# A change to a kernel

A Trainium2 kernel in raw Bass. Each change is traced through the code before it is run; then its result is given, and at the end why.

## The kernel

This version passes the check below. Parts that the changes do not touch are left out, as marked.

~~~python
import concourse.bass as bass
from concourse import mybir
from contextlib import ExitStack
P = 128
def build(nc, a, out):
    fp32 = mybir.dt.float32
    i32 = mybir.dt.int32
    f16 = mybir.dt.float16
    b16 = mybir.dt.bfloat16
    f8 = mybir.dt.float8e3
    ALU = mybir.AluOpType
    ACT = mybir.ActivationFunctionType
# ... lines 13 to 15 left out
    E, DE = a["edge_attr_64"].shape
    NB = -(-N // P)
    NP = NB * P
    NTAIL = N - (NB - 1) * P
    J = 17
    GE = P * J
    NG = -(-E // GE)
    PTAIL = (E - (NG - 1) * GE) // J
    assert PTAIL * J == E - (NG - 1) * GE
    NT = NG * J
    PADNODE = NP - 1
    QB = 7
    NQ = NB // QB
    QN = QB * P
# ... lines 30 to 33 left out
    WIN = P + 2 * MARGIN
# ... lines 35 to 39 left out
    WD = 5
    NW = N // WD
    assert NW * WD == N
    SUBW = 50
    SD_ = WD * SUBW
    NS_ = NW // SUBW
    assert NS_ * SUBW == NW
    WG = -(-NW // P)
# ... lines 48 to 65 left out
    REP = 4
    HC4 = -(-NB * WD // REP) * REP
# ... lines 68 to 71 left out
    UNITS = [(2 * u, min(2 * u + 2, NS_)) for u in range(-(-NS_ // 2))]
    NU = len(UNITS)
    PIECES = NB // QB
    RING = 4
    PCS = NU * PIECES
    LASTP = 7
    ALL = PCS * LASTP
    TAIL = 8
    BE = [(SD_ * s1) // P for _, s1 in UNITS[:-1]] + [NB]
    MOST = max(b - a_ for a_, b in zip([0] + BE, BE)) * P
# ... lines 82 to 96 left out
    with ExitStack() as ctx:
        def sb(name, shape, dt=fp32):
            return ctx.enter_context(nc.sbuf_tensor(name, shape, dt))
        def sem(name):
            return ctx.enter_context(nc.semaphore(name))
        XN = sb("XN", [P, NP])
        HN = sb("HN", [P, NP])
        HR = sb("HR", [P, NP])
        AGN = sb("AGN", [P, NP])
        AT = sb("AT", [P, NP])
        TB = sb("TB", [P, NP])
        RBW = sb("RBW", [P, WG * P * WD])
        RB = RBW[:, 0:NP]
        S5 = sb("S5", [P, 2 * SD_ * QB // 2])
# ... lines 111 to 115 left out
        srcI = sb("srcI", [P, NT], i32)
# ... lines 117 to 122 left out
        WT = sb("WT", [P, 6, P])
        WN = sb("WN", [P, 5, P])
        We2 = sb("We2", [P, P])
        BC = sb("BC", [P, 4])
        BR = sb("BR", [P, 7, P])
        CN = sb("CN", [P, NB])
# ... lines 129 to 140 left out
        HL = [AGN, HN]
# ... lines 142 to 147 left out
        me = sb("me", [P, 1], i32)
        SC = sb("SC", [P, 8, 2])
        iot = sb("iot", [P, WIN], f16)
        I16 = sb("I16", [P, P], f16)
        O16 = sb("O16", [P, P], f16)
        U16 = O16
        valid = sb("valid", [P, J])
        fl = sb("fl", [P, 6])
        fs = sb("fs", [P, 6])
        flag = sb("flag", [P, 1], i32)
        gwin = S5[:, 400:400 + NT]
# ... lines 159 to 165 stand in the diff
        lane = sb("lane", [P, 1])
        CN16 = sb("CN16", [P, NB + 1], f16)[:, 0:NB]
        vw = sb("vw", [P, WG])
        cw = sb("cw", [P, WG])
        iw = sb("iw", [P, WG])
        rowA = sb("rowA", [P, WG], i32)
        stI = sb("stI", [P, WG], i32)
        CW = sb("CW", [P, WG, WD])
        o = 0
        srcK = AT[:, o:o + KJ].bitcast(i32)
        dstK = AT[:, o + KJ:o + 2 * KJ].bitcast(i32)
        KP = AT[:, o + 2 * KJ:o + 3 * KJ].bitcast(i32)
        smpI = AT[0:1, o + 3 * KJ:o + 3 * KJ + NR].bitcast(i32)
        smpF = AT[0:1, o + 3 * KJ + NR:o + 3 * KJ + 2 * NR]
        junk = TB[:, 0:WG * NR]
        NWS = WG * P
        KW, LI, HI_, DI = (AT[:, k * NWS:(k + 1) * NWS].bitcast(i32) for k in range(4))
        o = 46 * P
        shI = AT[:, o + (4 + WD) * WG:o + (5 + WD) * WG].bitcast(i32)
        cd = AT[:, o:o + 2 * WG].rearrange("p (k g) -> p k g", k=2)
        cI = AT[:, o + 2 * WG:o + 4 * WG].bitcast(i32).rearrange("p (k g) -> p k g", k=2)
        cD = AT[:, o + 4 * WG:o + (4 + WD) * WG].bitcast(i32).rearrange("p (k g) -> p k g", k=WD)
        LF, CF, VF = (AT[:, k * NWS:(k + 1) * NWS] for k in range(1, 4))
        D5, *PJ = (RBW[:, k * NWS:(k + 1) * NWS] for k in range(2, 5))
# ... lines 190 to 195 stand in the diff
        TS = [TB[:, k * MOST:(k + 1) * MOST] for k in range(2)]
        o = 2 * MOST
        LW = J * P // 2
        EWD = J * DE
        OWD = (WIN + (J - 1) * REACH) // 2
        T14 = o + J * WIN
        TT = [[t[:, z + k * MOST:z + (k + 1) * MOST] for k in range(2)] for t, z in ((TB, T14), (AT, o))]
# ... lines 203 to 216 stand in the diff
        NRM, NRT, BND = (TB[:, z + 16 * k:z + 16 * k + 16] for k in range(3))
        LKS = [(0, 10), (10, J)]
# ... lines 219 to 228 stand in the diff
        def reach(j):
            return slice(0, WIN) if j == 0 else slice(PARTS[PART[j]][2], PARTS[PART[j]][2] + REACH)
        def hot_row(g, j):
            z = WIN + (j - 1) * REACH
            return OHW[g % 2][:, 0:WIN] if j == 0 else OHW[g % 2][:, z:z + REACH]
        PS = ctx.enter_context(nc.psum_tensor("PS", [P, 4096], fp32))
        TW = PS[:, 0:3072].rearrange("p (t c) -> p t c", c=256)
        AG2 = [PS[:, 3072:3072 + SD_], PS[:, 3584:3584 + SD_]]
        SMP = PS[:, 2048:2048 + NR]
        CH = PS[:, 3584:4096]
        LTP = PS[:, 3072:3584].bitcast(f16)
        LKP = [PS[:, 512 * (5 + k):512 * (5 + k) + (j1 - j0) * NB].rearrange("p (j b) -> p j b", b=NB)
               for k, (j0, j1) in enumerate(LKS)]
        SPARE = [PS[:, 3072:3584], PS[:, 3584:4096]]
        SM = PS[:, 3072:3073]
        AGB = [PS[:, 512 * k:512 * k + 2 * SD_] for k in range(3)]
# ... lines 245 to 252 stand in the diff
        s_idx = sem("indices_loaded")
        s_pad = sem("pads_set")
        s_wt = sem("weights_transposed")
        s_x = sem("x_loaded")
# ... lines 257 to 274 left out
        s_at = sem("AT_ready")
        s_hid0, s_tb0, s_y0 = sem("hidden_0"), sem("hidden_relu_0"), sem("rows_0")
        s_yb0, s_var0, s_sd0, s_nr0 = (sem(n) for n in ("rows_read_0", "variance_0", "deviation_0", "factors_0"))
        s_hid, s_tb, s_y, s_yfree = sem("hidden"), sem("TB_ready"), sem("rows"), sem("rows_read")
# ... lines 279 to 299 left out
        s_al = [sem(f"adjacency_loaded_{k}") for k in range(RING)]
        s_af = [sem(f"adjacency_free_{k}") for k in range(RING)]
# ... lines 302 to 308 left out
        s_oht, s_lk, s_lkf = sem("lanes_hot"), sem("counts_looked_up"), sem("lookup_free")
        s_nsp, s_nsq, s_ns = sem("source_counts_ready"), sem("source_roots_ready"), sem("source_factors_ready")
        s_ahl, s_eam, s_eae = sem("edge_split"), sem("edges_summed"), sem("edge_sums_added")
        s_scale = sem("scale_ready")
        s_res = sem("residual_ready")
        s_row = sem("bias_rows_ready")
        s_aes, s_ahi = sem("edge_features_scaled"), sem("edge_high_ready")
# ... lines 316 to 332 stand in the diff
        def idx(p, u):
            return NU * (p - 1) + u
        def ats(p, u):
            return NS_ + idx(p, u) + 1
        def splits(p, u):
            return 2 * NQ + idx(p, u) + 1
        def late(p, u):
            return NU * (p - 4) + u + 1
        def normed(p, u):
            return NU * {4: 0, 5: 1, 7: 2}[p] + u + 1
        def made(p, u):
            return NU * {1: 0, 2: 1, 3: 2, 4: 3, 6: 4}[p] + u + 1
# ... lines 345 to 348 left out
            return (b1 - b0) * P
        def node_cols(u):
            b0, b1 = blocks(u)
            return slice(b0 * P, b1 * P)
# ... lines 353 to 359 stand in the diff
        def unit_cols(u):
            return SD_ * UNITS[u][0], SD_ * UNITS[u][1]
        def slot_turns(m):
            return len(range(m, PCS, RING))
        TURN_AT = {170: 2, 184: 4, 220: 6, 234: 8}
        WEIGHT_AT = {270: (0, 4), 286: (4, 6)}
        assert WA == 2 and WG == 10
        def own(lo_, hi_):
            out_ = []
            for b in range(lo_ // P, min(-(-hi_ // P), NB)):
                lo, hi = max(P * b, lo_), min(P * b + P, hi_)
                if lo < hi:
                    out_.append((b, lo - P * b, lo - lo_, hi - lo))
# ... lines 373 to 390 left out
        flags = {}
# ... lines 392 to 395 left out
        def _(sp):
# ... lines 397 to 406 left out
            for k, w in enumerate(["L1_gnn_W1", "L1_gnn_W2", "L1_gnn_W3", "L1_gnn_W4", "L2_gnn_Wn"]):
                sp.dma_start(WN[:, k, :], a[w][:, :]).then_inc(s_w, 16)
            for k in range(2):
                sp.dma_start(We2[DE * k:DE * k + DE, :], a["L2_gnn_We"][:, :]).then_inc(s_w, 16)
            with nc.allow_non_contiguous_dma(reason="a bias of 128 words on partitions"):
                for k, b in enumerate(["L0_gnn_b1", "L1_gnn_b1", "L1_gnn_b2", "L1_gnn_b3"]):
                    sp.dma_start(BC[:, k:k + 1], a[b].rearrange("(p o) -> p o", o=1)).then_inc(s_w, 16)
# ... lines 414 to 417 left out
            for t, name in ((srcI, "src"), (dstI, "dst")):
                v = t[:, :].rearrange("p (g j) -> p g j", j=J)
                whole = a[name][0:(NG - 1) * GE].rearrange("(g e) -> g e", e=GE)
                for j0, w, _ in PARTS:
                    sp.dma_start(v[:, 0:NG - 1, j0:j0 + w],
                                 whole[:, P * j0:P * (j0 + w)].rearrange("g (p j) -> p g j", j=w)).then_inc(s_idx, 16)
                    e0 = (NG - 1) * GE + PTAIL * j0
                    sp.dma_start(v[0:PTAIL, NG - 1, j0:j0 + w], a[name][e0:e0 + PTAIL * w].rearrange("(p j) -> p j", j=w)).then_inc(s_idx, 16)
# ... lines 426 to 429 left out
            for s in range(NS_):
                if s == 5:
                    sp.wait_ge(s_cr, 1)
                    with nc.allow_non_contiguous_dma(reason="a word of each node"):
                        sp.dma_start(cnt_d.rearrange("(g p d) -> p g d", p=P, d=WD), CW[:, :, :]).then_inc(s_cv, 16)
                        sp.wait_ge(s_cv, 16)
                        sp.dma_start(CN[:, :], cnt_d[0:NP].rearrange("(b p) -> p b", p=P)).then_inc(s_cn, 16)
# ... lines 437 to 465 left out
            def general(p):
                h = blk(HR if p else XN)
                if p:
                    sp.wait_ge(s_gh, p)
                tables(p, h, h if p in SELF else zero)
                sp.wait_ge(*scattered(p, NT))
                if p == 0:
                    sp.wait_ge(s_split, NQ)
                if p == 4:
                    sp.dma_start(blk(HL[0]), rows(Ed)).then_inc(s_agn, 16)
                    sp.wait_ge(s_ax, 2 * NQ)
                sp.dma_start(blk(HL[p % 2]), rows(Gd)).then_inc(s_agn, 16)
                sp.wait_ge(s_agn, 16 * (p + 1 + (p >= 4)))
            sp.wait_ge(s_oh, NW // WB)
            for k in range(3):
                sp.wait_ge(s_aw[k], 16 * len(range(k, NS_, 3)))
            with sp.If(flags["sp"]):
                tables("cnt", ones[:, :].unsqueeze(1).to_broadcast(flat), zero)
                sp.wait_ge(*scattered("cnt", NT))
                with nc.allow_non_contiguous_dma(reason="one word of each row"):
                    sp.dma_start(CN[:, :], rows(Gd)[:, :, 0]).then_inc(s_cn2, 16)
# ... lines 487 to 490 left out
                tables("attr", blk(HN), zero)
                attr_tiles()
                sp.wait_ge(*scattered("attr", NT))
                sp.dma_start(Ed[:, :], Gd[:, :]).then_inc(s_dv2, 16)
                sp.wait_ge(s_dv2, 32)
                for p in range(LASTP + 1):
                    general(p)
            with sp.Else():
# ... lines 499 to 505 stand in the diff
                        sp.wait_ge(s_at, ats(3, NU - 1))
                        for k in range(2):
                            sp.wait_ge(s_ew[k], 16 * len(range(k, NG, 2)))
                        sp.dma_start(RB, Wd[:, MARGIN:MARGIN + NP]).then_inc(s_ewl, 16)
                    sp.wait_ge(s_af[m], slot_turns(m) * (p - 1) + i // RING + 1)
                    c_ = SD_ * QB
                    sp.dma_start(SLOTS[m][:, 0:(s1 - s0) * c_].rearrange("p (s c) -> p s c", c=c_),
                                 Ad[s0:s1].rearrange("s p c -> p s c")[:, :, j * c_:(j + 1) * c_]).then_inc(s_al[m], 16)
            sp.wait_ge(s_out, 16 * (NU + 1))
        @block.gpsimd
        def _(pool):
# ... lines 517 to 575 left out
            def general(p):
                pool.wait_ge(s_tab, 32 * (PASSES.index(p) + 1))
                def tile(g, j, t, n):
                    pool.wait_ge(s_stage, NT * PASSES.index(p) + t + 1)
                    pool.sem_inc(s_scrap, 1)
                    g_.indirect_dma_start(out=msg, out_offset=None, in_=Hd[:, :],
                                          in_offset=bass.IndirectOffsetOnAxis(ap=si[:, 0:1], axis=0)).then_inc(s_g[p], 16)
                    g_.indirect_dma_start(out=old, out_offset=None, in_=Gd[:, :],
                                          in_offset=bass.IndirectOffsetOnAxis(ap=di[:, 0:1], axis=0)).then_inc(s_old[p], 16)
                    pool.wait_ge(s_new, NT * PASSES.index(p) + t + 1)
                    pool.sem_inc(s_scrap, 1)
                    g_.indirect_dma_start(out=Gd[:, :], out_offset=bass.IndirectOffsetOnAxis(ap=xi[:, 0:1], axis=0),
                                          in_=new, in_offset=None, bounds_check=NP - 1,
                                          oob_is_err=False).then_inc(scattered(p, 0)[0], 16)
                tiles(pool, tile)
# ... lines 591 to 595 left out
            def bias_1():
                pool.wait_ge(s_split, 2 * NQ)
                residual_bias(1)
            def bias_5():
                pool.wait_ge(s_split, splits(5, NU - 1))
                pool.wait_ge(s_tb, idx(5, NU - 1) + 1)
                residual_bias(5)
            with pool.If(flags["pool"]):
                pool.wait_ge(s_un, NS_)
# ... lines 605 to 614 left out
            with pool.Else():
                def weighted(g):
                    e3 = AE[g % 2].rearrange("p (j f) -> p j f", j=J)
                    pool.wait_ge(s_aem, g + 1)
                    g_.tensor_tensor(e3, e3, NS[:, g * J:(g + 1) * J].unsqueeze(2).to_broadcast([P, J, DE]), ALU.mult).then_inc(s_aes, 1)
# ... lines 620 to 625 left out
        def _(dve):
# ... lines 627 to 780 left out
            def plus_one(loaded, plus):
                dve.wait_ge(loaded, 16)
                v.tensor_scalar(c1[:, :], CN[:, :], 1.0, None, ALU.add).then_inc(plus, 1)
# ... lines 784 to 800 left out
            def last_windows(s):
# ... lines 802 to 804 left out
                dve.wait_ge(s_cm, SUBW * (s + 1))
# ... lines 806 to 817 left out
            for t in range(NW):
# ... lines 819 to 824 left out
                if t in range(12, 12 + 4 * NQ, 4):
# ... lines 826 to 831 left out
                    strays((t - 260) // 6)
                if t == 6 * SUBW + 10:
                    v.tensor_scalar(LOI, srcI[:, :], P - 1, None, ALU.bitwise_and)
                    dve.drain()
# ... lines 836 to 841 stand in the diff
                    if (t + WB - 1) // (2 * P) > (t - 1) // (2 * P):
                        dve.wait_ge(s_ct, (t + WB - 1) // (2 * P) + 1)
                    if t >= WB * RINGS:
                        dve.wait_ge(s_cm, t - WB * (RINGS - 1))
                    hots_of(t)
                if t == 6 * SUBW:
# ... lines 848 to 864 left out
            def general(p):
                def tile(g, j, t, n):
                    m = NT * PASSES.index(p) + t + 1
                    v.tensor_copy(si[:, :], srcI[:, ds(t, 1)])
                    v.tensor_copy(di[:, :], dstI[:, ds(t, 1)])
                    v.tensor_scalar(Dg, ident[:, :], dstF[:, ds(t, 1)], None, ALU.mult).then_inc(s_stage, 1)
                    dve.wait_ge(s_bc, m)
                    v.tensor_scalar(M, PB, dstF[:, ds(t, 1)], None, ALU.is_equal)
                    dve.drain()
                    v.tensor_tensor_reduce(out=ML, in0=M, in1=low, scale=1.0, scalar=0.0,
                                           op0=ALU.mult, op1=ALU.add, accum_out=cl[:, :])
                    dve.drain()
                    v.tensor_scalar(far[:, :], cl[:, :], 0.5, FAR, ALU.is_gt, ALU.mult)
                    dve.drain()
                    dve.wait_ge(s_g[p], 16 * (t + 1))
                    if p == "attr":
                        v.tensor_tensor(xi[:, :], far[:, :], dstF[:, ds(t, 1)], ALU.add)
                        dve.wait_ge(s_attr, 16 * (t + 1))
                        v.tensor_tensor(msg, msg, at, ALU.mult).then_inc(s_m, 1)
                        dve.drain().then_inc(s_held, 1)
                    else:
                        v.tensor_tensor(xi[:, :], far[:, :], dstF[:, ds(t, 1)], ALU.add).then_inc(s_m, 1)
                    dve.wait_ge(s_cmb, m)
                    dve.sem_inc(s_scrap, 1)
                    dve.wait_ge(s_old[p], 16 * (t + 1))
                    v.tensor_tensor(new, PC, old, ALU.add).then_inc(s_new, 1)
                    dve.wait_ge(*scattered(p, t + 1))
                    dve.sem_inc(s_scrap, 1)
                tiles(dve, tile)
            with dve.If(flags["dve"]):
# ... lines 895 to 900 left out
                v.tensor_copy(blk(HN), dinv[:, :].unsqueeze(2).to_broadcast([P, NB, P])).then_inc(s_deg2, 1)
# ... lines 902 to 904 left out
                for q in range(NQ):
                    cols = slice(q * QN, (q + 1) * QN)
                    dve.wait_ge(s_ax, q + 1)
                    v.tensor_copy(AT[:, cols], PS[:, 0:QN]).then_inc(s_axf, 1)
# ... lines 909 to 911 left out
            def bias(k, n):
                return BR[:, k, :].unsqueeze(1).to_broadcast([P, n, P])
            def rows_0(q):
                cols = slice(q * QN, (q + 1) * QN)
                y = Y0[q % 2]
                dve.wait_ge(s_y0, q + 1)
                v.tensor_tensor(three(y), three(y), bias(0, QB), ALU.add)
                dve.drain()
                v.scalar_tensor_tensor(out=XN[:, cols], in0=y, scalar=0.0, in1=XN[:, cols], op0=ALU.max, op1=ALU.add).then_inc(s_yb0, 1)
# ... lines 921 to 936 left out
            def low_0(q):
                for b in range(q * QB, (q + 1) * QB):
                    cols = slice(b * P, (b + 1) * P)
                    if b == q * QB:
                        dve.wait_ge(s_hi, NQ + q + 1)
# ... lines 942 to 944 left out
            dve.wait_ge(s_aw[0], 16 * len(range(0, NS_, 3)))
# ... lines 946 to 983 left out
            def sums_read(p, u):
                if not (p == 1 and u == 0):
                    p_, u_ = (p, u - 1) if u else (p - 1, NU - 1)
                    if p_ == 1:
                        dve.wait_ge(s_hid, u_ + 1)
                    elif p_ in (2, 3):
                        dve.wait_ge(s_tb, idx(p_, u_) + 1)
# ... lines 991 to 997 stand in the diff
                    dve.wait_ge(s_tb, idx(p - 1, NU - 1) + 1)
                b0, b1 = blocks(u)
                c0, c1_ = unit_cols(u)
                cut = min(b1 * P, c1_)
                y = bank(p, u)
                if u == NU - 1:
                    v.memset(AS[u % 2][:, cut - b0 * P:(b1 - b0) * P], 0.0)
                for lo, hi, to in ((c0, cut, AS[u % 2][:, c0 - b0 * P:cut - b0 * P]), (cut, c1_, AS[(u + 1) % 2][:, 0:c1_ - cut])):
                    if lo < hi and p in (1, 2, 3):
                        last = v.scalar_tensor_tensor(out=to, in0=y[:, lo - c0:hi - c0], scalar=SC[:, p, 1:2], in1=RB[:, lo:hi],
                                                      op0=ALU.mult, op1=ALU.mult)
                    elif lo < hi and p > 5:
                        last = v.scalar_tensor_tensor(out=to, in0=y[:, lo - c0:hi - c0], scalar=SC[:, p, 1:2], in1=TB[:, lo:hi],
                                                      op0=ALU.mult, op1=ALU.subtract)
                    elif lo < hi:
                        last = v.tensor_scalar(to, y[:, lo - c0:hi - c0], SC[:, p, 1:2], None, ALU.mult)
                last.then_inc(s_at, 1)
            def general_sums(p, u):
                dve.wait_ge(s_agg, idx(p, u) + 1)
                sums_read(p, u)
                n = slot_cols(u)
                if p in (1, 2, 3):
                    v.tensor_tensor(AS[u % 2][:, 0:n], wide(p, u)[:, 0:n], RB[:, node_cols(u)], ALU.mult).then_inc(s_at, 1)
                else:
                    v.tensor_copy(AS[u % 2][:, 0:n], wide(p, u)[:, 0:n]).then_inc(s_at, 1)
            def next_rows(p, u):
                n = slot_cols(u)
                dve.wait_ge(s_y, idx(p, u) + 1)
                v.tensor_tensor(three(temp(p, u)), three(Y[:, 0:n]), spread(dinv, u), ALU.mult).then_inc(s_t, 1)
# ... lines 1027 to 1029 left out
            def leave(p, u):
                b0, b1 = blocks(u)
                n = b1 - b0
                dve.wait_ge(s_y, idx(p, u) + 1)
# ... lines 1034 to 1061 left out
            def second(p, u):
# ... lines 1063 to 1066 left out
                v.tensor_tensor(three(t), three(x2), bias(3, n), ALU.add).then_inc(s_x2f, 1)
# ... lines 1068 to 1074 left out
            def neighbours(p, u):
# ... lines 1076 to 1078 left out
                dve.wait_ge(s_y, idx(6, u) + 1)
# ... lines 1080 to 1102 left out
            def hot(g):
                dve.wait_ge(s_bl[g % 2], 16 * (g // 2 + 1))
                if g >= 2:
                    dve.wait_ge(s_lk, 2 * (g - 1))
                v.tensor_scalar(OHT[g % 2], BL[g % 2], lane[:, 0:1], None, ALU.is_equal).then_inc(s_oht, 1)
# ... lines 1108 to 1119 stand in the diff
            def bound(g):
                dve.wait_ge(s_ael[g % 2], 16 * len(PARTS) * (g // 2 + 1))
                v.tensor_reduce(mxe[:, g % 2:g % 2 + 1], AE[g % 2], axis=AX, op=ALU.max, apply_absolute_value=True).then_inc(s_aem, 1)
            def scale(g):
# ... lines 1124 to 1126 left out
                v.tensor_scalar(mie[:, :], mce[:, :].bitcast(i32), 0x7F800000, None, ALU.bitwise_and)
                dve.drain()
                v.tensor_scalar(SCE[:, g % 2, 0:1].bitcast(i32), mie[:, :], -1.0, float((254 + CENTRE) << 23), ALU.mult, ALU.add)
                v.tensor_scalar(SCE[:, g % 2, 1:2].bitcast(i32), mie[:, :], float(-(CENTRE << 23)), None, ALU.add)
# ... lines 1131 to 1160 left out
            with dve.If(flags["dve"]):
                for p in range(1, LASTP + 1):
# ... lines 1163 to 1172 left out
                    general(p)
                    for u in range(NU):
                        general_sums(p, u)
                        rows_read(p, u)
                        if p in LAG["norm"]:
                            normalise(p, u)
                        if p == 4:
                            second(p, u)
# ... lines 1181 to 1202 stand in the diff
                    if n in LOOK_AT:
                        degrees(LOOK_AT[n])
                        if LOOK_AT[n] == NG - 1:
                            v.tensor_scalar(NS, NS, 1.0, None, ALU.add).then_inc(s_nsp, 1)
                    if n == LP[-1] + 1:
                        dve.wait_ge(s_nsq, 1)
                        v.reciprocal(NS, NS).then_inc(s_ns, 1)
                    if n == PCS:
                        bound(0)
                        bound(1)
                    if n == PCS + 6:
# ... lines 1214 to 1226 left out
        def _(act):
# ... lines 1228 to 1238 left out
            for q in range(NQ):
                if q == 3:
                    act.wait_ge(s_ltp, 1)
                    c.copy(V4[0][:, 0:WA * P, :], PS[:, 0:WA * P].unsqueeze(2).to_broadcast([P, WA * P, REP])).then_inc(s_ct, 1)
                cols = slice(q * QN, (q + 1) * QN)
                c.activation(HI[0][:, cols], XN[:, cols], ACT.Copy, scale=SC[:, 0, 0:1]).then_inc(s_hi, 1)
            def sub_sums(s):
                act.wait_ge(s_un, s + 1)
                c.activation(AT[:, SD_ * s:SD_ * (s + 1)], AG2[s % 2], ACT.Copy, scale=SC[:, 0, 1:2]).then_inc(s_at, 1)
            for s in range(NS_):
# ... lines 1249 to 1252 left out
                for k, (i0, i1) in enumerate(EV[:NEA]):
# ... lines 1254 to 1262 left out
                    for t in range(SUBW * s + i0, SUBW * s + i1):
# ... lines 1264 to 1270 left out
                        if t in WEIGHT_AT:
                            k0, k1 = WEIGHT_AT[t]
                            act.wait_ge(s_wt, k1)
                            c.copy(WT[:, k0:k1, :].rearrange("p k f -> p (k f)"), SPARE[s % 2][:, 0:(k1 - k0) * P]).then_inc(s_wtc, k1 - k0)
                    m = NEV * s + k
                    b = 4 * (m % 3)
                    act.wait_ge(s_cm, SUBW * s + i1)
# ... lines 1278 to 1281 left out
            act.wait_ge(s_aw[2], 16 * len(range(2, NS_, 3)))
# ... lines 1283 to 1286 left out
            def relu_0(q):
                act.wait_ge(s_hid0, q + 1)
                if q >= 2:
                    act.wait_ge(s_y0, q - 1)
                for h in range(2):
                    last = c.activation(TB[:, (q % 2) * QN + h * UN:(q % 2) * QN + (h + 1) * UN], X0[h], ACT.Relu, bias=BC[:, 0:1])
                last.then_inc(s_tb0, 1)
# ... lines 1294 to 1314 left out
            def squares():
                c.activation(Q[:, 0:4 * P], WN[:, 1:5, :].rearrange("p k f -> p (k f)"), ACT.Square)
                c.activation(Q[:, 4 * P:5 * P], WN[:, 0, :], ACT.Square)
                c.activation(Q[:, 5 * P:7 * P], WT[:, 2:4, :].rearrange("p k f -> p (k f)"), ACT.Square)
                c.activation(Q[:, 7 * P:7 * P + 3], BC[:, 1:4], ACT.Square)
# ... lines 1320 to 1323 left out
            def hidden(p, u):
                n = slot_cols(u)
                if p == 1:
                    act.wait_ge(s_hid, u + 1)
                else:
# ... lines 1329 to 1335 stand in the diff
                c.activation(SD[:, b0:b1], VE[:, b0:b1], ACT.Sqrt).then_inc(s_sd, 1)
            def turned(p, u):
                n = slot_cols(u)
                act.wait_ge(s_z, late(p, u))
                if p == 4:
                    if u >= 2:
                        act.wait_ge(s_x2, u - 1)
                    else:
                        act.wait_ge(s_y, idx(3, NU - 1) + 1)
                    c.copy(TS[u % 2][:, 0:n], Z[:, 0:n]).then_inc(s_tb, 1)
                else:
                    if p == 5 and u == 0:
                        act.wait_ge(s_x2, NU)
                        act.wait_ge(s_split, splits(4, NU - 1))
                    if p == 6:
                        act.wait_ge(s_y, idx(6, u) + 1)
                    c.copy(TB[:, node_cols(u)], Z[:, 0:n]).then_inc(s_tb, 1)
# ... lines 1353 to 1368 left out
            def lanes(g):
                if g >= 2:
                    act.wait_ge(s_oht, g - 1)
                act.dma_start(BL[g % 2], lo_d.rearrange("r p -> (r p)")[g * J * P:(g + 1) * J * P].partition_broadcast(P)).then_inc(s_bl[g % 2], 16)
# ... lines 1373 to 1390 left out
            with act.If(flags["act"]):
                for p in range(1, LASTP + 1):
# ... lines 1393 to 1395 left out
                    if p == 4:
                        for q in range(NQ):
                            act.wait_ge(s_ax, NQ + q + 1)
                            c.copy(RB[:, q * QN:(q + 1) * QN], PS[:, 0:QN]).then_inc(s_axf, 1)
# ... lines 1400 to 1417 left out
            with act.Else():
# ... lines 1419 to 1421 left out
                for n in range(ALL + TAIL):
# ... lines 1423 to 1425 left out
                    for p_, u in DUE["hidden"].get(n, ()):
                        hidden(p_, u)
# ... lines 1428 to 1434 left out
                            high(p_, u)
                        if p_ == 7:
                            store(u)
                    for p_, u in DUE["turn"].get(n, ()):
# ... lines 1439 to 1445 stand in the diff
                    if n == LP[-1] + 1:
                        act.wait_ge(s_nsp, 1)
                        c.activation(NS, NS, ACT.Sqrt).then_inc(s_nsq, 1)
                        act.wait_ge(s_lk, 2 * NG)
                        load(0)
                        load(1)
                    if n == PCS + 6:
                        edge_high(0)
                    if n in EDGES_AT and EDGES_AT[n] + 1 < NG:
                        edge_high(EDGES_AT[n] + 1)
                    if n == PCS + 7:
# ... lines 1457 to 1465 left out
        def _(pe):
            t_ = nc.tensor
# ... lines 1468 to 1471 left out
            def measured_lane(n):
                pe.wait_ge(s_c1, n)
                t_.matmul(MS[0:1, 0:P], mx[:, 0:1], ident[:, :], start=True, stop=True).then_inc(s_c2, 1)
            def measured_line(n):
                pe.wait_ge(s_c3, n)
                t_.matmul(MS[:, P:P + 1], ones[0:1, :], m1[0:1, 0:1], start=True, stop=True).then_inc(s_c4, 1)
            pe.wait_ge(s_cst, 1)
            pe.wait_ge(s_smf, 1)
            t_.matmul(SMP, ones[0:1, :], smpF, start=True, stop=True).then_inc(s_smb, 1)
# ... lines 1481 to 1499 left out
            for s in range(NS_):
                done = 0
                for i in range(SUBW):
                    t = SUBW * s + i
                    if t == 6 * SUBW:
                        pe.wait_ge(s_wtc, 6)
                        pe.wait_ge(s_at, 4)
                        pe.wait_ge(s_f1, 1)
                        t_.matmul(CH[:, 0:6], ones[:, :], fl[:, 0:6], start=True, stop=True).then_inc(s_f2, 1)
                    if t == 7 * SUBW:
                        pe.wait_ge(s_at, 5)
# ... lines 1511 to 1515 left out
                    if t in TURN_AT:
                        g = TURN_AT[t]
                        pe.wait_ge(s_dec, 2)
                        pe.wait_ge(s_at, s - 1)
# ... lines 1520 to 1525 left out
                    if t in WEIGHT_AT:
                        k0, k1 = WEIGHT_AT[t]
                        pe.wait_ge(s_w, 16 * 24)
                        pe.wait_ge(s_at, s - 1)
# ... lines 1530 to 1545 left out
                    if s and i >= LEAD:
                        if i == LEAD:
                            pe.wait_ge(s_ev, NEA * s)
                            pe.wait_ge(s_ed, s)
                            if s >= 3:
                                pe.wait_ge(s_at, s - 2)
                            if s == 1:
                                pe.wait_ge(s_split, NQ)
# ... lines 1554 to 1562 left out
            pe.wait_ge(s_ev, NEA * NS_)
            pe.wait_ge(s_ed, NS_)
            pe.wait_ge(s_at, NS_ - 2)
# ... lines 1566 to 1568 left out
            def general(p):
                def tile(g, j, t, n):
                    m = NT * PASSES.index(p) + t + 1
                    pe.wait_ge(s_stage, m)
                    t_.matmul(PB, ones[:, :], Dg, start=True, stop=True).then_inc(s_bc, 1)
                    pe.wait_ge(s_m, m)
                    t_.matmul(PC, M, msg, start=True, stop=True).then_inc(s_cmb, 1)
                tiles(pe, tile)
            def turned_rows(n, t, loaded):
                pe.wait_ge(s_agn, 16 * loaded)
                for q in range(NQ):
                    if n + q:
                        pe.wait_ge(s_axf, n + q)
                    for b in range(QB):
# ... lines 1583 to 1612 stand in the diff
                t_.matmul(N2, ones[:, :], Q[:, 4 * P:7 * P + 3], start=True, stop=True).then_inc(s_nrm, 1)
            def hidden(p, u):
                pe.wait_ge(s_at, ats(1, u))
# ... lines 1616 to 1622 stand in the diff
                    pe.wait_ge(s_t, idx(p, u))
                elif p > 3:
                    pe.wait_ge(s_yfree, late(p, u) - 1)
                if p in (1, 2, 3):
                    pe.wait_ge(s_tb, idx(p, u) + 1)
                else:
                    pe.wait_ge(s_at, ats(p, u))
                if p >= 6 and u == 0:
                    pe.wait_ge(s_tb, idx(p - 1, NU - 1) + 1)
                for b in range(b1 - b0):
                    y = Y[:, b * P:(b + 1) * P]
                    t_b = (TS if p < 4 else AS)[u % 2][:, b * P:(b + 1) * P]
# ... lines 1635 to 1646 left out
            def turn(p, u):
# ... lines 1648 to 1652 left out
                if p > 4 or u:
                    p_, u_ = (p, u - 1) if u else (p - 1, NU - 1)
                    pe.wait_ge(s_tb, idx(p_, u_) + 1)
# ... lines 1656 to 1659 left out
            def second(p, u):
                b0, b1 = blocks(u)
                pe.wait_ge(s_tb, idx(4, u) + 1)
                if u:
                    pe.wait_ge(s_x2f, u)
                for b in range(b1 - b0):
                    last = t_.matmul(X2[:, b * P:(b + 1) * P], TS[u % 2][:, b * P:(b + 1) * P], WN[:, 4, :], start=True, stop=True)
                last.then_inc(s_x2, 1)
            def general_sums(p, u):
                b0, b1 = blocks(u)
                if idx(p, u) >= 3:
                    pe.wait_ge(s_at, NS_ + idx(p, u) - 2)
                for b in range(b0, b1):
                    last = t_.transpose(wide(p, u)[:, (b - b0) * P:(b - b0 + 1) * P], HL[p % 2][:, b * P:(b + 1) * P], ident[:, :])
# ... lines 1674 to 1689 stand in the diff
                pv = SLOTS[m][:, 0:w_ * SD_ * QB].rearrange("p (s h c) -> p s h c", h=QB, c=SD_)
                for h in range(QB):
                    k = QB * j + h
                    for part in (hi, lo):
                        last = mm(y.rearrange("p (s c) -> p s c", c=SD_), part[:, k * P:(k + 1) * P], pv[:, :, h, :],
                                  start=k == 0 and part is hi)
                last.then_inc(s_af[m], 1)
            def lookup(g):
                pe.wait_ge(s_oht, g + 1)
                for k, (j0, j1) in enumerate(LKS):
                    if g:
                        pe.wait_ge(s_lkf, 2 * (g - 1) + k + 1)
                    for j in range(j0, j1):
                        last = mm(LKP[k][:, j - j0, :], OHT[g % 2][:, j * P:(j + 1) * P], CN16, start=True)
                    last.then_inc(s_lk, 1)
            def edge_scale(g):
# ... lines 1706 to 1708 left out
                t_.matmul(SM, onesB, mxe[:, g % 2:g % 2 + 1], start=True, stop=True).then_inc(s_esm, 1)
            def edge_group(g):
                pe.wait_ge(s_ahl, g + 1)
                if g:
                    pe.wait_ge(s_eae, g + 1)
                for j in range(J):
# ... lines 1715 to 1721 stand in the diff
                        pe.wait_ge(s_nrd, 1)
                    if p in (2, 3):
                        measured_lane(p)
                        measured_line(p)
                    general(p)
                    if p == 4:
                        turned_rows(NQ, HL[0], 5)
                    pe.wait_ge(s_agn, 16 * (p + 1 + (p >= 4)))
                    for u in range(NU):
                        general_sums(p, u)
                        for step in STEPS:
# ... lines 1733 to 1742 stand in the diff
                            if step == "rows" and p_ == 5 and u == 0:
                                pe.wait_ge(s_ewl, 16)
                            STEPS[step](p_, u)
                    if n // PCS + 1 in (2, 3) and n % PCS == 4:
                        measured_lane(n // PCS + 1)
                    if n // PCS + 1 in (2, 3) and n % PCS == 5:
                        measured_line(n // PCS + 1)
                    if n in LOOK_AT:
                        lookup(LOOK_AT[n])
                    if n == PCS + 1:
                        pe.wait_ge(s_lkf, 2 * NG)
                        edge_scale(0)
                    if n in EDGES_AT:
                        g = EDGES_AT[n]
                        if g + 1 < NG:
                            edge_scale(g + 1)
                        if g == 0:
                            pe.wait_ge(s_tb, idx(1, NU - 1) + 1)
# ... lines 1761 to 1780 left out
~~~

## The check

Each version is built for the chip and then run in the instruction-level simulator with its race detector on. The run must end, and the outputs must be finite and agree with the reference within bounds. A version can fail by a data race, a semaphore race, a deadlock, NaN or inf, wrong values, a read of memory that it has not written, or a refusal by the build. The simulator fills memory that was never written with NaN and refuses most reads of bytes that still belong to an earlier tile.

## Change 1, to the kernel above

~~~diff
--- before.py
+++ after.py
@@ -159,7 +159,9 @@
         EW = sb("EW", [P, 2, WIN])
         SCE = sb("SCE", [P, 2, 2])
         mxe = sb("mxe", [P, 2], b16)
-        onesB = S5[:, :].bitcast(b16)[:, 512:512 + P]
+        onesB = S5[:, :].bitcast(b16)[:, 2 * REP * 420:2 * REP * 420 + P]
+        HIH = S5[:, 0:REP * NT // 2].bitcast(f16).rearrange("p (t r) -> p t r", r=REP)
+        assert REP * NT // 2 <= REP * 420
         mie = sb("mie", [P, 1], i32)
         mce = sb("mce", [P, 1])
         NS = dstI[:, :].bitcast(fp32)
@@ -190,6 +192,7 @@
         GW = RBW[:, 3 * NWS:3 * NWS + WG * RUN].bitcast(i32)
         TF, TG = PJ[0][:, 0:NT], PJ[1][:, 0:NT]
         LOI = D5[:, 0:NT].bitcast(i32)
+        HII = PJ[1][:, 0:NT].bitcast(i32)
         LOH = D5[:, NT:NT + (NT + 1) // 2].bitcast(f16)[:, 0:NT]
         LOB = PJ[0][:, 0:LKC * P // 2].bitcast(f16)
         AS = [AT[:, k * MOST:(k + 1) * MOST] for k in range(2)]
@@ -203,14 +206,11 @@
         BL = [AT[:, o + k * LW:o + (k + 1) * LW].bitcast(f16) for k in range(2)]
         OHT = [AT[:, o + (2 + k) * LW:o + (3 + k) * LW].bitcast(f16) for k in range(2)]
         z = o
-        MK = TB[:, z:z + (J * NB + 1) // 2].bitcast(f16)[:, 0:J * NB].rearrange("p (j b) -> p j b", b=NB)
-        z += (J * NB + 1) // 2
+        NB4 = -(-NB // REP) * REP
+        MK = TB[:, z:z + J * NB4 // 2].bitcast(f16).rearrange("p (j b) -> p j b", b=NB4)
+        z += J * NB4 // 2
         WM = TB[:, z:z + J * NB].rearrange("p (j b) -> p j b", b=NB)
         z += J * NB
-        HIH = TB[:, z:z + (NT + 1) // 2].bitcast(f16)[:, 0:NT]
-        z += (NT + 1) // 2
-        HII = TB[:, z:z + NT].bitcast(i32)
-        z += NT
         Q = TB[:, z:z + 7 * P + 3]
         assert z + 7 * P + 3 <= T14
         z = T14 + 2 * MOST
@@ -219,10 +219,10 @@
         A16 = [t[:, 0:(NB * SD_ + 3) // 4].bitcast(f8)[:, 0:NB * SD_] for t in (HN, HR, TB)]
         HOT0, VAL0 = 6144, 7168
         assert 2 * HOT0 >= NB * SD_ and HOT0 + WB * RINGS * SLOT <= 2 * NP
-        assert VAL0 >= RING * SD_ * QB and VAL0 + REP * NWS <= 2 * NP
+        assert VAL0 >= RING * SD_ * QB and VAL0 + REP * NWS + HC4 <= 2 * NP
         HOT = TB[:, :].bitcast(f16)[:, HOT0:HOT0 + WB * RINGS * SLOT]
         V4 = [t[:, :].bitcast(f16)[:, VAL0:VAL0 + REP * NWS].rearrange("p (t r) -> p t r", r=REP) for t in (HN, HR)]
-        iotC = S5[:, :].bitcast(f16)[:, 0:HC4]
+        iotC = HN[:, :].bitcast(f16)[:, VAL0 + REP * NWS:VAL0 + REP * NWS + HC4]
         AE = [AT[:, o + k * EWD:o + (k + 1) * EWD] for k in range(2)]
         AHL = [AT[:, o + (2 + k) * EWD:o + (3 + k) * EWD].bitcast(f16).rearrange("p (j f) -> p j f", j=J) for k in range(2)]
         OHW = [TB[:, o + k * OWD:o + (k + 1) * OWD].bitcast(f16) for k in range(2)]
@@ -245,8 +245,9 @@
         X0 = [PS[:, 2560:2560 + UN], PS[:, 3072:3072 + UN]]
         Y0 = [PS[:, 512:512 + QN], PS[:, 1536:1536 + QN]]
         Y, Z, Y2, X2, X1 = (PS[:, 512 * k:512 * k + MOST] for k in (3, 4, 5, 6, 7))
+        AG1 = PS[:, 3584:3584 + 2 * SD_]
         MS = PS[:, 2048:2048 + P + 1]
-        N1, N2 = PS[:, 1024:1024 + 4 * P], PS[:, 2048:2048 + 3 * P + 3]
+        N1, N2 = PS[:, 512:512 + 4 * P], PS[:, 2048:2048 + 3 * P + 3]
         PB, PC = PS[:, 3072:3072 + P], PS[:, 3584:3584 + P]
         s_w = sem("weights_loaded")
         s_cst = sem("constants_ready")
@@ -316,17 +317,24 @@
         LAG = {"hidden": {1: 2}, "rows": {1: 4, 2: 2, 3: 2, 4: 1, 5: 1, 6: 1, 7: 1}, "norm": {4: 2, 5: 2, 7: 2},
                "turn": {4: 4, 5: 4, 6: 3}, "second": {4: 5}, "low": {1: 5, 2: 3, 3: 3, 4: 6, 5: 3, 6: 2}}
         SOON = {"turn": {4: 7, 5: 7, 6: 5}, "second": {4: 8}, "low": {4: 9}}
+        PAIR = 2 * PIECES
+        def turn_of(n):
+            i = n % PCS
+            return (i % 2, i // 2) if n < PAIR else divmod(i, PIECES)
+        def end_of(p, u):
+            return PAIR - 2 + u if p == 1 and u < 2 else PCS * (p - 1) + PIECES * u + PIECES - 1
         def due(step):
             at_ = {}
             for p, lag in LAG[step].items():
                 for u in range(NU):
                     late = SOON.get(step, {}).get(p, lag) if u == NU - 2 else lag
-                    at_.setdefault(PCS * (p - 1) + PIECES * u + PIECES - 1 + late, []).append((p, u))
+                    at_.setdefault(end_of(p, u) + late, []).append((p, u))
             return at_
         DUE = {step: due(step) for step in LAG}
+        ENDS = {end_of(p, u): (p, u) for p in range(1, LASTP + 1) for u in range(NU)}
         NEED = [next(k + 1 for k in range(NU) if BE[k] >= min(QB * (j + 1), NB)) for j in range(PIECES)]
         EP = [PCS + 8 + g * (2 * PCS - 12) // (NG - 1) for g in range(NG)]
-        LP = [PIECES + 1 + g * (PCS - PIECES - 6) // (NG - 1) for g in range(NG)]
+        LP = [PAIR + 1 + g * (PCS - PAIR - 6) // (NG - 1) for g in range(NG)]
         EDGES_AT = {n: g for g, n in enumerate(EP)}
         LOOK_AT = {n: g for g, n in enumerate(LP)}
         assert len(EDGES_AT) == NG and len(LOOK_AT) == NG
@@ -353,7 +361,9 @@
         def temp(p, u):
             return TT[1 if p == 6 else 0][u % 2][:, 0:slot_cols(u)]
         def bank(p, u):
-            return AGB[idx(p, u) % 3]
+            return AG1 if p == 1 and u == 1 else AGB[idx(p, u) % 3]
+        def hidden_bank(u):
+            return X1 if u else Y
         def wide(p, u):
             k = 512 * (idx(p, u) % 3)
             return PS[:, k:k + MOST]
@@ -499,7 +509,7 @@
                 sp.dma_start(RB, dinv_d.partition_broadcast(P)).then_inc(s_rb, 16)
                 for n in range(ALL):
                     p, i = n // PCS + 1, n % PCS
-                    u, j = divmod(i, PIECES)
+                    u, j = turn_of(n)
                     s0, s1 = UNITS[u]
                     m = i % RING
                     if p == 4 and i == 4 * PIECES:
@@ -836,6 +846,14 @@
                     v.tensor_copy(LOH, LOI).then_inc(s_lo, 1)
                 if t == 6 * SUBW + 2:
                     plus_one(s_cn, s_sq)
+                if t == 6 * SUBW + 20:
+                    dve.drain()
+                    v.tensor_scalar(HII, srcI[:, :], 7, None, ALU.logical_shift_right)
+                    v.tensor_copy(CN16, CN[:, :])
+                    dve.drain()
+                if t in (6 * SUBW + 25, 6 * SUBW + 30):
+                    half = slice(0, NT // 2) if t == 6 * SUBW + 25 else slice(NT // 2, NT)
+                    v.tensor_copy(HIH[:, half, :], HII[:, half].unsqueeze(2).to_broadcast([P, half.stop - half.start, REP]))
                 if t == 8 * SUBW:
                     factors(s_sr, s_deg)
                 if t % WB == 0:
@@ -991,7 +1009,7 @@
                     else:
                         dve.wait_ge(s_y, idx(p_, u_) + 1)
             def sums(p, u):
-                i = PIECES * u + PIECES - 1
+                i = end_of(p, u) % PCS
                 dve.wait_ge(s_af[i % RING], slot_turns(i % RING) * (p - 1) + i // RING + 2)
                 sums_read(p, u)
                 if p > 5 and u == 0:
@@ -1108,12 +1126,13 @@
             def degrees(g):
                 if g + 1 < NG:
                     hot(g + 1)
-                v.tensor_tensor(MK, iot[:, 0:NB].unsqueeze(1).to_broadcast([P, J, NB]),
-                                HIH[:, g * J:(g + 1) * J].unsqueeze(2).to_broadcast([P, J, NB]), ALU.is_equal)
+                v.tensor_tensor(MK.rearrange("p j (b r) -> p j b r", r=REP),
+                                iot[:, 0:NB4].rearrange("p (b r) -> p b r", r=REP).unsqueeze(1).to_broadcast([P, J, NB4 // REP, REP]),
+                                HIH[:, g * J:(g + 1) * J, :].unsqueeze(2).to_broadcast([P, J, NB4 // REP, REP]), ALU.is_equal)
                 dve.drain()
                 for k, (j0, j1) in enumerate(LKS):
                     dve.wait_ge(s_lk, 2 * g + k + 1)
-                    v.tensor_tensor(WM[:, j0:j1, :], LKP[k], MK[:, j0:j1, :], ALU.mult).then_inc(s_lkf, 1)
+                    v.tensor_tensor(WM[:, j0:j1, :], LKP[k], MK[:, j0:j1, 0:NB], ALU.mult).then_inc(s_lkf, 1)
                 dve.drain()
                 v.tensor_reduce(NS[:, g * J:(g + 1) * J], WM, axis=AX, op=ALU.add)
                 dve.drain()
@@ -1181,22 +1200,17 @@
                         if p < LASTP:
                             low_half(p, u)
             with dve.Else():
-                v.tensor_scalar(HII, srcI[:, :], 7, None, ALU.logical_shift_right)
-                v.tensor_copy(CN16, CN[:, :])
-                dve.drain()
-                v.tensor_copy(HIH, HII)
-                dve.drain()
                 hot(0)
                 for n in range(ALL + TAIL):
                     p, i = n // PCS + 1, n % PCS
-                    if p <= LASTP and i % PIECES == PIECES - 1:
-                        sums(p, i // PIECES)
+                    if n in ENDS:
+                        sums(*ENDS[n])
                     for step in ("low", "rows", "norm", "second"):
                         for p_, u in DUE[step].get(n, ()):
                             STEPS[step](p_, u)
-                    if n == PIECES - 1:
+                    if n == PAIR - 1:
                         lengths()
-                    if n == PIECES:
+                    if n == PAIR:
                         bounds()
                     if p in (2, 3):
                         measure_steps(p, i)
@@ -1329,7 +1343,7 @@
                     act.wait_ge(s_at, ats(p, u))
                 if idx(p, u) >= 2:
                     act.wait_ge(s_y, idx(p, u) - 1)
-                c.activation(TS[u % 2][:, 0:n], X1[:, 0:n] if p == 1 else AS[u % 2][:, 0:n], ACT.Relu, bias=BC[:, p:p + 1]).then_inc(s_tb, 1)
+                c.activation(TS[u % 2][:, 0:n], hidden_bank(u)[:, 0:n] if p == 1 else AS[u % 2][:, 0:n], ACT.Relu, bias=BC[:, p:p + 1]).then_inc(s_tb, 1)
             def root(p, u):
                 b0, b1 = blocks(u)
                 act.wait_ge(s_var, normed(p, u))
@@ -1439,7 +1453,7 @@
                         turned(p_, u)
                     for p_, u in DUE["second"].get(n, ()):
                         high(p_, u)
-                    if n == PIECES - 1:
+                    if n == PAIR - 1:
                         lengths()
                     if n in LOOK_AT and LOOK_AT[n] + 2 < NG:
                         lanes(LOOK_AT[n] + 2)
@@ -1583,30 +1597,26 @@
                         last = t_.transpose(PS[:, b * P:(b + 1) * P], t[:, (q * QB + b) * P:(q * QB + b + 1) * P], ident[:, :])
                     last.then_inc(s_ax, 1)
                 pe.wait_ge(s_axf, n + NQ)
-            with pe.If(flags["pe"]):
-                pe.wait_ge(s_at, NS_)
-                general("cnt")
-                general("attr")
-                general(0)
-                turned_rows(0, HL[0], 1)
             def hidden_0(q):
                 if q:
                     pe.wait_ge(s_tb0, q)
                 for h in range(2):
                     last = t_.matmul(X0[h], WT[:, 0, :], AT[:, q * QN + h * UN:q * QN + (h + 1) * UN], start=True, stop=True)
                 last.then_inc(s_hid0, 1)
-            pe.wait_ge(s_at, NS_)
-            hidden_0(0)
-            for q in range(NQ):
-                if q + 1 < NQ:
-                    hidden_0(q + 1)
-                pe.wait_ge(s_tb0, q + 1)
-                if q >= 2:
-                    pe.wait_ge(s_yb0, q - 1)
-                for b in range(QB):
-                    last = t_.matmul(Y0[q % 2][:, b * P:(b + 1) * P], TB[:, (q % 2) * QN + b * P:(q % 2) * QN + (b + 1) * P], WT[:, 1, :],
-                                     start=True, stop=True)
-                last.then_inc(s_y0, 1)
+            def node_stage(between):
+                pe.wait_ge(s_at, NS_)
+                hidden_0(0)
+                for q in range(NQ):
+                    if q + 1 < NQ:
+                        hidden_0(q + 1)
+                    pe.wait_ge(s_tb0, q + 1)
+                    if q >= 2:
+                        pe.wait_ge(s_yb0, q - 1)
+                    for b in range(QB):
+                        last = t_.matmul(Y0[q % 2][:, b * P:(b + 1) * P], TB[:, (q % 2) * QN + b * P:(q % 2) * QN + (b + 1) * P], WT[:, 1, :],
+                                         start=True, stop=True)
+                    last.then_inc(s_y0, 1)
+                    between(q)
             def lengths():
                 pe.wait_ge(s_sqr, 1)
                 t_.matmul(N1, ones[:, :], Q[:, 0:4 * P], start=True, stop=True)
@@ -1616,7 +1626,7 @@
                 if u:
                     pe.wait_ge(s_tb, u)
                 n = slot_cols(u)
-                t_.matmul(X1[:, 0:n], WN[:, 0, :], AS[u % 2][:, 0:n], start=True, stop=True).then_inc(s_hid, 1)
+                t_.matmul(hidden_bank(u)[:, 0:n], WN[:, 0, :], AS[u % 2][:, 0:n], start=True, stop=True).then_inc(s_hid, 1)
             def node_rows(p, u):
                 b0, b1 = blocks(u)
                 if p in (1, 2, 3) and idx(p, u) or p == 4 and u == 0:
@@ -1674,16 +1684,16 @@
                 last.then_inc(s_agg, 1)
             def piece(n):
                 p, i = n // PCS + 1, n % PCS
-                u, j = divmod(i, PIECES)
+                u, j = turn_of(n)
                 c0_, c1_ = unit_cols(u)
                 y = bank(p, u)[:, 0:c1_ - c0_]
                 m = i % RING
                 hi, lo = HI[p % 2], LO[p % 2]
                 if j == 0 and idx(p, u) >= 3:
                     pe.wait_ge(s_at, NS_ + idx(p, u) - 2)
-                if n == 2 * PIECES:
+                if n == 4 * PIECES:
                     pe.wait_ge(s_nrd, 1)
-                if u == 0:
+                if u == 0 or n < PAIR:
                     pe.wait_ge(s_split, NQ + j + 1 if p == 1 else splits(p - 1, NEED[j] - 1))
                 pe.wait_ge(s_al[m], 16 * (slot_turns(m) * (p - 1) + i // RING + 1))
                 w_ = (c1_ - c0_) // SD_
@@ -1715,7 +1725,19 @@
                     last = mm(CH[:, reach(j)], AHL[g % 2][:, j, :], hot_row(g, j), start=j == 0)
                 last.then_inc(s_eam, 1)
             STEPS = {"hidden": hidden, "rows": node_rows, "turn": turn, "second": second}
+            BEHIND = 3
+            EARLY = 2 * (NQ - BEHIND)
+            def pieces_between(q):
+                if q >= BEHIND:
+                    piece(2 * (q - BEHIND))
+                    piece(2 * (q - BEHIND) + 1)
             with pe.If(flags["pe"]):
+                pe.wait_ge(s_at, NS_)
+                general("cnt")
+                general("attr")
+                general(0)
+                turned_rows(0, HL[0], 1)
+                node_stage(lambda q: None)
                 for p in range(1, LASTP + 1):
                     if p == 1:
                         lengths()
@@ -1733,10 +1755,11 @@
                             if p in LAG[step]:
                                 STEPS[step](p, u)
             with pe.Else():
-                for n in range(ALL + TAIL):
+                node_stage(pieces_between)
+                for n in range(EARLY, ALL + TAIL):
                     if n < ALL:
                         piece(n)
-                    if n == PIECES - 1:
+                    if n == PAIR - 1:
                         lengths()
                     for step in STEPS:
                         for p_, u in DUE[step].get(n, ()):
~~~

### Trace

1. The diff, in order.
 - `onesB` moves in S5. New `HIH` sits at S5[0:REP*NT//2], with an assert.
 - `HII` moves to `PJ[1]`.
 - MK is padded to NB4. The old HIH and HII leave TB, so Q moves down.
 - `iotC` moves from S5 to the tail of HN.
 - New `AG1` is in bank 7. `N1` moves from bank 2 to bank 1.
 - `turn_of`, `end_of`, `ENDS`, and new LP spacing.
 - `bank(1,1)` becomes AG1. `hidden_bank(0)` becomes Y.
 - SP picks unit and piece with `turn_of`.
 - DVE writes HII, CN16 and HIH inside the window loop, and `degrees` reads the repeated HIH.
 - DVE and ACT run lengths at PAIR-1, and DVE runs bounds at PAIR.
 - PE wraps layer 0 in `node_stage`, runs 8 pieces inside it, and waits s_nrd at piece 28.

2. Constants. WG == 10, NS_*50 == NW, and NQ = NB // 7 with `assert WG == 10` give NW 1200 or 1250. NB divisible by 7 selects N = 6250, NB = 49, NP = 6272. Then SD_ = 250, NS_ = 25, NU = 13, PIECES = 7, PCS = 91, PAIR = 14, NQ = 7. J divides E. The new assert bounds NT by 840. E = 17*6250 would give NG = 49 and NT = 833, which is inferred and used below.

3. S5 space. Its width is 1750 words. HIH takes 0 to 1666. onesB takes bf16 elements 3360 to 3488, words 1680 to 1744, under 1750. They are disjoint. `gwin = S5[:, 400:400+NT]` lies under HIH, so is gwin still live at t = 325? PE at t = 300 waits `s_f1` for `fl`, and the strays steps run from t = 260. A DVE stray step far beyond 300 would stall behind `s_cm`, so the flag work is over by then. A use of gwin after that would be in left-out lines, which cannot be settled here.

4. iotC. HC4 = 248, so it takes f16 elements 12288 to 12536 of 12544. V4 ends at 12288, A16[0] uses words 0 to 3063, and the ring needs 7000 elements below 7168. These are disjoint. The write of iotC and any early use of HN's last words are left out. The move is needed, because HIH would overwrite the old place during the windows.

5. HII, CN16 and HIH. RBW is 6400 words and PJ[1] is 5120 to 6400, so HII at 5120 to 5953 misses LOI (from 2560) and LOB (from 3840). The last TURN_AT is 234, before t = 320. `plus_one(s_cn, s_sq)` at t = 302 waited for CN, so the CN16 copy reads loaded data. A drain stands between HII and the t = 325 and 330 copies. The halves 0:416 and 416:833 cover NT. RB's later DMA over PJ[1] follows `factors(s_sr, s_deg)` at t = 400, through dinv_d. No stale read appears.

6. MK. NB4 = 52, and J*52/2 = 442 words exactly. z: 1024, 1466, 2299. Q ends at 3198, below T14 = 1024 + 17*WIN. All three operands of the compare have shape [P, 17, 13, 4], at most three free dimensions, matching the 3-D patterns that the Trainium skill (DVE scalar operands) names for tensor_tensor. WM reads only `MK[:, j0:j1, 0:NB]`. iot[0:52] is inside WIN.
 Does Q now hit live bytes? relu_0 uses TB 0 to 1792. A16[2] ends at 3063, and ACT waits `s_aw[2]` before. HOT begins at 3072, but `s_hid0` follows the last window matmul. Q is free.

7. Order of pieces. turn_of gives n = 0: (0,0), 1: (1,0), 12: (0,6), 13: (1,6), 14: (2,0), 90: (12,6). SP and PE both use m = i % 4, so slot contents agree. PE needs 8 early pieces: q = 3..6 issue 0..7, and EARLY = 2*(7-3) = 8, after which the loop starts at 8. sums(1,0) waits s_af[0] >= 3+2 = 5, met by pieces 0, 4, 8, 12 plus the initial one; sums(1,1) waits s_af[1] >= 5, met by 1, 5, 9, 13.

8. Can PE stall in node_stage? At q = 3 piece(0) waits s_split >= 8, that is low_0(0) on DVE. PE has already issued rows 0..3 and hidden 4. Both rows_0 and the relus up to 3 can finish. Only a DVE lag beyond 3 chunks would hang; that loop (lines 946 to 983) is left out. The name BEHIND = 3 fits a shorter lag, but the line is not visible.

9. Banks in node_stage. Y0 holds banks 1 to 4 and X0 holds 5 and 6. Pieces write bank 0 (AGB[0]) and bank 7 (AG1, 3584 to 4084). Bank 0's window readers are closed by `s_ev, NEA * NS_` and `s_ed, NS_`. Bank 7's last reader, sub_sums, is closed by `pe.wait_ge(s_at, NS_)`. The two accumulation groups interleave but sit in different banks, so each `start` clears only its own bank's bits, as the Trainium skill (PSUM) states.

10. lengths at n = 13. N1 covers bank 1 and N2 bank 4, both formerly Y0. Piece 12 waited s_split >= 14, after rows_0(6), so these reads are over. Next writer of bank 1: idx 1 uses AG1, so idx 4 at n = 28, which is `4 * PIECES` and waits s_nrd. Bank 2 is taken at n = 14 and no longer holds N1.
 In the general path `wide(1,1)` is bank 1, but PE waits s_nrd before `general(p)`.

11. Possible cycle at n = 13. DVE sums(1,1) waits `s_hid` >= 1, which PE gives at n = 14 by hidden(1,0). Before it PE runs lengths, waiting s_sqr, which follows the ACT squares. The DVE lengths sits after sums(1,1). If it only consumes `s_nrm`, as PE's increment suggests, PE passes lengths, issues piece 14 (idx 2, no s_at wait; slot 2 free) and hidden(1,0) with s_at 26. DVE then goes on. ACT blocked on DVE roots holds nothing that hidden(1,0) needs, since u = 0 skips s_tb. The cycle does not close.

12. Hidden banks. hidden(1,0) writes Y (bank 3), ACT reads it, and node_rows(1,0) waits s_tb >= 1 before overwriting. hidden(1,1) overwrites bank 7 after `s_at` 27, when sums(1,1) has read AG1, and hidden(1,2) waits s_tb >= 2. Piece for idx 3 (bank 0) waits s_at 26; idx 5 (bank 2) waits 28. Both match their readers.

13. Lookups. LP = 15 + g*71//48, distinct, last 86, so the length assert holds. The first lookup at 15 uses banks 5 and 6, whose X0 readers are finished. The wait for low_0(6) orders CN16 and the hot lanes through s_oht. bounds at 14 precedes low(1,0) at 17.

14. Weighing. No printed line gives a fault. Residual doubts are the left-out uses of gwin, the writer of iotC in HN, and the DVE lag in layer 0. The riskiest new access is AG1 in bank 7 during layer 0 and its reuse by X1, closed by `pe.wait_ge(s_at, NS_)` and `pe.wait_ge(s_at, ats(1, u))`. The forecast is a pass.

Verdict before the run: it passes the check (chance of passing: 77 in 100).

### Result

The version passed the check. It also gave the right result on a Trainium2 chip.

## Why change 1 passed

A near version deadlocked:

~~~text
DeadlockException: Deadlock detected!
simulate(): machine quiescent with 16 timeline(s) still parked — deadlock:
  core 0 I-12435: parked on SemWait { wait: SyncWait { sync_type: semaphore, id: 176, ant_name: Some("lengths_known"), wait_mode: sem_ge_imm, wait_value: Some(1), wait_reg: None }, receive_overhead_ns: 8 }
  core 0 I-20369: parked on SemWait { wait: SyncWait { sync_type: semaphore, id: 155, ant_name: Some("AT_ready"), wait_mode: sem_ge_imm, wait_value: Some(27), wait_reg: None }, receive_overhead_ns: 12 }
[cut]
~~~

From that version to this one:

~~~diff
--- before.py
+++ after.py
@@ -363,4 +363,6 @@
         def bank(p, u):
             return AG1 if p == 1 and u == 1 else AGB[idx(p, u) % 3]
+        def hidden_bank(u):
+            return X1 if u else Y
         def wide(p, u):
             k = 512 * (idx(p, u) % 3)
@@ -1342,5 +1344,5 @@
                 if idx(p, u) >= 2:
                     act.wait_ge(s_y, idx(p, u) - 1)
-                c.activation(TS[u % 2][:, 0:n], X1[:, 0:n] if p == 1 else AS[u % 2][:, 0:n], ACT.Relu, bias=BC[:, p:p + 1]).then_inc(s_tb, 1)
+                c.activation(TS[u % 2][:, 0:n], hidden_bank(u)[:, 0:n] if p == 1 else AS[u % 2][:, 0:n], ACT.Relu, bias=BC[:, p:p + 1]).then_inc(s_tb, 1)
             def root(p, u):
                 b0, b1 = blocks(u)
@@ -1625,5 +1627,5 @@
                     pe.wait_ge(s_tb, u)
                 n = slot_cols(u)
-                t_.matmul(X1[:, 0:n], WN[:, 0, :], AS[u % 2][:, 0:n], start=True, stop=True).then_inc(s_hid, 1)
+                t_.matmul(hidden_bank(u)[:, 0:n], WN[:, 0, :], AS[u % 2][:, 0:n], start=True, stop=True).then_inc(s_hid, 1)
             def node_rows(p, u):
                 b0, b1 = blocks(u)
@@ -1764,6 +1766,4 @@
                             if step == "rows" and p_ == 5 and u == 0:
                                 pe.wait_ge(s_ewl, 16)
-                            if step == "hidden" and u == 0:
-                                pe.wait_ge(s_at, ats(1, 1))
                             STEPS[step](p_, u)
                     if n // PCS + 1 in (2, 3) and n % PCS == 4:
~~~

The tight place is bank 7. `AG1` holds the unit-1 sums of pass 1, in the bank where `X1` lies, and DVE must issue `sums(1, 1)` only after unit 0's hidden matmul. `sums_read(1, 1)` waits `s_hid` for 1, and only PE's `hidden(1, 0)` gives that.

The near version wrote `X1` for every unit. To save the unread `AG1`, it put `pe.wait_ge(s_at, ats(1, 1))` before `hidden(1, 0)`. With NS_ = 25 that is 27, the increment that `sums(1, 1)` makes after its own `s_hid` wait. PE waits for DVE and DVE for PE. The message shows one side: I-20369 on `AT_ready` for 27, likely PE. The DVE wait on `s_hid` is not among the two printed lines; by the code it belongs in the cut part. The `lengths_known` wait is likely downstream, since DVE calls `lengths()` after `sums(1, 1)`.

Now `hidden_bank(0)` is `Y`, bank 3, so `hidden(1, 0)` needs only `ats(1, 0)` = 26 and the cycle is gone. Bank 3 is free: piece 12 waited `s_split` for 14, which comes after the layer-0 rows, and `node_rows(1, 0)` waits `s_tb` for 1 before reusing it. `X1` is first written by `hidden(1, 1)`, behind `pe.wait_ge(s_at, ats(1, u))` = 27, when `AG1` has been read.

The deciding rule, that waits must not form a cycle, comes from code and message.

The trace in hindsight. The forecast was right. Steps 11 and 12 decided it: 11 walks `sums(1,1)`, `s_hid` and `hidden(1,0)` with `s_at` 26 and finds no cycle, and 12 shows bank 3 and bank 7 reused only after their readers. 

Step 3 on `gwin`, step 4 on the writer of `iotC`, step 8 on the DVE lag and step 11 on the body of DVE's `lengths` rested on left-out lines; E in step 2 was inferred. The pass settles, for the simulated run, that the layer-0 lag does not hang and that no misplaced `gwin` or `iotC` access was caught. The correct chip result is consistent with this but does not by itself prove each ordering.

To carry over. When a change lets two PSUM accumulations run interleaved and one borrows a later step's bank, check that the wait guarding the borrowed bank is not for an increment that itself sits behind that later step; follow each engine's issue order across the pair.
